# A change to a kernel

A Trainium2 kernel in raw Bass. Each change is traced through the code before it is run; then its result is given, and at the end why.

## The inputs

From the reference program:

~~~python
kernel_name = 'mk_gps_d2_gnn_r8_6b84e8'
~~~

The reference program's inputs, by name, type and shape:

~~~text
x: float32 [1250, 768]
src: int32 [20000]
dst: int32 [20000]
L0_gnn_W: float32 [64, 64]
L0_gnn_attn_l: float32 [1, 12, 64]
L0_gnn_attn_r: float32 [1, 12, 64]
L0_gnn_W_res: float32 [64, 64]
L0_mix_w_qkv: float32 [768, 2304]
L0_mix_w_proj: float32 [768, 768]
L0_mix_b_proj: float32 [768]
L0_ffn_router_w: float32 [8, 768]
L0_ffn_router_b: float32 [8]
L0_ffn_expert_w: float32 [8, 768, 768]
L0_ffn_expert_b: float32 [8, 768]
L1_gnn_W1: float32 [768, 768]
L1_gnn_b1: float32 [768]
L1_gnn_W2: float32 [768, 768]
L1_gnn_b2: float32 [768]
L1_mix_w_qkv: float32 [768, 2304]
L1_mix_w_proj: float32 [768, 768]
L1_mix_b_proj: float32 [768]
L1_ffn_Wg: float32 [8, 768]
L1_ffn_bg: float32 [8]
L1_ffn_W1: float32 [8, 768, 384]
L1_ffn_b1: float32 [8, 384]
L1_ffn_W2: float32 [8, 384, 768]
L1_ffn_b2: float32 [8, 768]
~~~

## The kernel

This version passes the check below. Parts that the changes do not touch are left out, as marked.

~~~python
import concourse.bass as bass
from concourse import mybir
F32 = mybir.dt.float32
FR = mybir.dt.float32r
BF16 = mybir.dt.bfloat16
F16 = mybir.dt.float16
I32 = mybir.dt.int32
U32 = mybir.dt.uint32
ALU = mybir.AluOpType
ACT = mybir.ActivationFunctionType
AX = mybir.AxisListType
P = 128
N = 1250
NT, T = 10, 125
C = 768
# ... lines 16 to 29 left out
CH = [(0, 418), (418, 416), (834, 416)]
XNB = 3
# ... lines 32 to 45 left out
START = [N - WD * (w + 1) for w in range(WIDE)] + NARROW
WIDTH = [WD] * WIDE + [a - b for a, b in zip([START[WIDE - 1]] + NARROW, NARROW)]
assert sum(WIDTH) == N and max(WIDTH) == WD
# ... lines 49 to 60 left out
assert WQ + sum(NSPANS) == NW
# ... lines 62 to 73 left out
QC = [(o, 250) for o in range(0, N, 250)]
YB = {1: 4}
class Jobs:
    def __init__(self):
        self.owner, self.at, self.bank, self.banks = [], {}, [], 8
    def add(self, name, owners):
        self.at[name] = len(self.owner)
        for o in owners:
            self.bank.append(len(self.owner) % self.banks)
            self.owner.append(o)
    def last_in(self, b, m):
        return max((k for k in range(m) if self.bank[k] == b), default=None)
    def filled(self, m):
        return sum(o is not None for o in self.owner[:m + 1])
    def emptied(self, who, m):
        return sum(o == who for o in self.owner[:m + 1])
def plan_jobs():
# ... lines 91 to 117 left out
    for L in (1, 2, 3):
        if L in (1, 3):
            j.add(f"rank{L}", [v])
            j.add(f"tokens{L}", [v])
            if L == 1:
                j.add("deg_rows", [a] * 3)
                j.add("deg_cols", [a])
        else:
# ... lines 126 to 139 stand in the diff
            j.add("conv2", [a] * 20)
            for t in range(NT + 4):
                if t < NT:
                    j.add(f"agg2_{t}", [v] * 2)
                if 2 <= t < NT + 2:
# ... lines 145 to 150 left out
def graph_transformer(nc, xn_d, y_d, x, src, dst, gW, gWT, gWresT, attnT, w0, wp0, bp0, rwT, rb, ewT, eb,
                      W1, b1c, W2, b2, w1, wp1, bp1, fgT, fbg, fW1, fb1, fW2, fb2, out):
    J = plan_jobs()
    cursor = [(nc.sbuf_base + 63) // 32 * 32]
    def sb(name, shape, dt=F32):
        n = 1
        for s in shape[1:]:
            n *= s
        n *= 2 if dt in (BF16, F16) else 4
        t = nc.alloc_sbuf_tensor_at(name, shape, dt, offset=cursor[0])
        cursor[0] += (n + 31) // 32 * 32
        return t[:]
    PS = nc.alloc_psum_tensor("PS", [P, 8, 512], F32)[:]
    X = sb("X", [T, NT, C])
    xt_base = cursor[0]
    XT = sb("XT", [P, KC, N])
    at_base = cursor[0]
    AT = sb("AT", [T, NT, N], FR)
    ident = sb("ident", [P, P])
    ones = sb("ones", [P, P])
# ... lines 171 to 184 left out
    before = sb("before", [T, T], BF16)
# ... lines 186 to 195 left out
    DT = sb("DT", [T, NT])
    base = cursor[0]
    top = nc.sbuf_usable_end // 32 * 32
    cursor[0] = top - XNB * C * 4
    XN = sb("XN", [T, XNB, C])
    cursor[0] = top - XNB * C * 4
    ARW = sb("ARW", [AR, N])
    cursor[0] = top - XNB * C * 4
# ... lines 204 to 209 left out
    cursor[0] = top - XNB * C * 4 - 8192
# ... lines 211 to 219 left out
    assert cursor[0] <= top - XNB * C * 4
    cursor[0] = base
# ... lines 222 to 226 left out
    assert cursor[0] <= top - XNB * C * 4 - 8192, cursor[0]
    cursor[0] = small
    QT = sb("QT", [P, KC, N])
    cursor[0] = at_base
    KR = sb("KR", [T, NT, C])
    BB = sb("BB", [T, C])
    assert cursor[0] <= at_base + NT * N * 4
    cursor[0] = (small + KC * N * 4 + 31) // 32 * 32
# ... lines 235 to 237 left out
    cursor[0] = top - XNB * C * 4 - 8192
    TQ = [sb("TQ_0", [P, 2, 418])]
    cursor[0] = top - XNB * C * 4 - 8192
    OHSB = sb("OHSB", [T, RING, SLOTS, P], BF16)
    assert cursor[0] <= top - XNB * C * 4 - 4096
    cursor[0] = top - XNB * C * 4 + N * 4 + 24
    TQ += [sb("TQ_1", [P, 2, 418])]
    cursor[0] = top - XNB * C * 4
    LO = sb("LO", [T, 3, C])
    cursor[0] = base + KC * C * 4
# ... lines 248 to 250 left out
    cursor[0] = base + 4000
    OHKB = sb("OHKB", [T, RING, SLOTS, KW], BF16)
    assert cursor[0] <= base + KC * C * 4
    cursor[0] = base
    RBS = [sb("RB_0", [T, 2, DMAX])]
    cursor[0] = rb_base = base + 5024 + 4 * 2 * DMAX * 4 + 2 * DMAX * 4 + 4 * P * 4 + 64
# ... lines 257 to 262 left out
    cursor[0] = top - XNB * C * 4 - 8192 - 4512
# ... lines 264 to 277 left out
    assert cursor[0] <= top - XNB * C * 4 - 8192
    cursor[0] = base + 5024
# ... lines 280 to 283 left out
    assert cursor[0] <= rb_base, (cursor[0], rb_base)
    cursor[0] = top - XNB * C * 4 - 8192
    WRB = sb("WRB", [T, WSLOTS - 4, 2, DMAX])
    assert cursor[0] <= top - XNB * C * 4
    WR = [WRA[:, i] for i in range(4)] + [WRB[:, i] for i in range(WSLOTS - 4)]
    cursor[0] = small
# ... lines 290 to 301 left out
    cursor[0] = ot_base
# ... lines 303 to 305 left out
    DROW = sb("DROW", [1, N])
# ... lines 307 to 319 left out
    cursor[0] = eb_base
    EBB1 = sb("EBB1", [P, NE, C])
    assert cursor[0] <= top - XNB * C * 4
    cursor[0] = xt_base
# ... lines 324 to 326 left out
    assert cursor[0] <= at_base
    cursor[0] = at_base
# ... lines 329 to 332 left out
    assert cursor[0] <= at_base + NT * N * 4
    cursor[0] = small
    QK = sb("QK", [P, KC, N])
# ... lines 336 to 339 left out
    assert cursor[0] <= top - XNB * C * 4
    cursor[0] = yg_base
    BB1 = sb("BB1", [T, 2, C])
    assert cursor[0] <= top - XNB * C * 4
    cursor[0] = gt_base
    SQQ = sb("SQQ", [P, 2, KC, len(QC)])
# ... lines 346 to 348 left out
    assert cursor[0] <= gt_base + NT * 2 * H * 4
    EBB = {1: EBB1, 3: EBB3}
    cursor[0] = base + KC * C * 4
    HH = sb("HH", [T, 2, NT, C], FR)
    hf_base = cursor[0]
    assert hf_base >= yg_base + 2 * C * 4
    HF = sb("HF", [T, 2, HC])
    ta_base = cursor[0]
    LR[3] = sb("LR3", [P, 2, T])
    cursor[0] = ta_base
    TA = sb("TA", [P, 2, 418])
# ... lines 360 to 367 stand in the diff
    x_in = [sem(f"x_in{g}") for g in range(len(XGROUPS))]
# ... lines 369 to 374 stand in the diff
    wide_ready, edge_f, ranged, table_ready = sem("wide_ready"), sem("edge_f"), sem("ranged"), sem("table_ready")
    oh_ready, oh_free, acc_done, at_ready, tr_filled, tr_emptied = (sem(s) for s in (
        "oh_ready", "oh_free", "acc_done", "at_ready", "tr_filled", "tr_emptied"))
    vz_ready, gmax_ready, arw_ready, r_exp, r_out, f_ready = (sem(s) for s in (
        "vz_ready", "gmax_ready", "arw_ready", "r_exp", "r_out", "f_ready"))
    wbd_ready, wbd_zero, iota_done = sem("wbd_ready"), sem("wbd_zero"), sem("iota_done")
    w_ready, w_left, acc_full, ut_ready, fin_pe, rdn_ready, n1_ready, fin_dve, pool_step = (sem(s) for s in (
        "w_ready", "w_left", "acc_full", "ut_ready", "fin_pe", "rdn_ready", "n1_ready", "fin_dve", "pool_step"))
    rb_in = [sem(f"rb_in{b}") for b in range(RSLOTS)]
    kexp, qexp, kvb_zero = sem("kexp"), sem("qexp"), sem("kvb_zero")
    gexp_in, gexp_out, gates_ready = sem("gexp_in"), sem("gexp_out"), sem("gates_ready")
    w_used, sum_step = sem("w_used"), sem("sum_step")
# ... lines 387 to 394 stand in the diff
    misc_in = sem("misc_in")
    y_cleared = sem("y_cleared")
    stage_done = sem("stage_done")
    xn_out = [sem(f"xn_out{b}") for b in range(XNB)]
    sel_ready, ranked, tab_ready, y_all = sem("sel_ready"), sem("ranked"), sem("tab_ready"), sem("y_all")
    eb_in = sem("eb_in")
    yg_in, yg_used = [sem(f"yg_in{b}") for b in range(YB[1])], sem("yg_used")
    gate_parts, gates_full, gates_in, ys_ready, acc_in, idx_ready = (sem(s) for s in (
        "gate_parts", "gates_full", "gates_in", "ys_ready", "acc_in", "idx_ready"))
    xg_in, turned_n, xgt_ready, y_filled, y_free, ys_out, hid_filled, hid_summed, hid_ready, ht_filled, \
        ht_ready = ({L: [sem(f"{n}{L}{b}") for b in range(2)] for L in (1, 3)} for n in (
# ... lines 406 to 413 left out
    def xn_stores(L, b):
        return 32 * (len(range(b, NT, XNB)) * (1 if L == 1 else 2))
    block_ctx = nc.Block()
    block = block_ctx.__enter__()
    R_ROWS = -(-H * N // C)
    assert R_ROWS * C <= 2 * N // P * P * C
# ... lines 420 to 425 left out
    last = lambda name, n: J.at[name] + n - 1
    used = [last(f"kv{NT - 1}", 4), last(f"kv{NT - 1}", 4), last(f"q0_{KC - 1}", 3), last(f"proj0_{NT - 1}", 2)] \
        + [None] * NE \
        + [last(f"q1b_{len(QC) - 1}", 3), last("k1", 18), last("v1", 18), last("proj1", 20), last("conv1", 20), last("conv2", 20)]
    @block.sync
    def _(sp):
# ... lines 432 to 456 left out
        def unit_left(u):
            sp.wait_ge(pe_filled, J.filled(used[u]))
# ... lines 459 to 476 left out
        sp.dma_start(BB, bp0.partition_broadcast(T)).then_inc(mix_bias, 16)
# ... lines 478 to 483 left out
        for n, (w, b) in enumerate(((rwT, rb), (fgT, fbg))):
            sp.dma_start(RWS[:, n], w.rearrange("(k p) e -> p k e", p=P)).then_inc(small_in, 16)
            sp.dma_start(RBI[:, n], b.partition_broadcast(T)).then_inc(small_in, 16)
        spare = 2 * N // P * P
        sp.dma_start(y_d[spare:, :], x[0:ET_MAX * P - spare, :]).then_inc(y_cleared, 16)
# ... lines 489 to 491 left out
        rows_d = y_d[0:R_ROWS, :].rearrange("r c -> (r c)")[0:H * N].rearrange("(h n) -> h n", n=N)
        sp.wait_ge(r_out, 16)
        for u, (c, p) in enumerate(UNITS):
# ... lines 495 to 499 left out
            sp.dma_start(RBS[u % RSLOTS][:, :, 0:nt * T],
                         rows_d[2 * p:2 * p + 2, t0 * T:(t0 + nt) * T].partition_broadcast(T)).then_inc(rb_in[u % RSLOTS], 16)
        sp.wait_ge(fin_dve, len(UNITS))
        load(U_EW)
        load(U_EW + 1)
        sp.dma_start(EBB1, eb.partition_broadcast(P)).then_inc(eb_in, 16)
        expert_loads(1, U_EW, U_MIX1)
# ... lines 507 to 512 stand in the diff
            unit_left(u - 2)
            load(u)
        sp.wait_ge(stage_done, 3)
        sp.dma_start(B1C, b1c).then_inc(misc_in, 16)
# ... lines 517 to 521 left out
        for t in range(NT):
            sp.wait_ge(dve_emptied, J.emptied("dve", J.at[f"agg2_{t}"] + 1))
# ... lines 524 to 528 left out
        sp.dma_start(BH, fb1.partition_broadcast(P)).then_inc(eb_in, 16)
        sp.dma_start(EBB3, fb2.partition_broadcast(P)).then_inc(eb_in, 16)
        expert_loads(3, U_FF, len(units))
        sp.wait_ge(acc_in, 32 * NT)
        sp.wait_ge(y_all, 2)
    @block.gpsimd
    def _(pool):
        nc.gpsimd.memset(ident, 0.0).then_inc(pool_step, 1)
        pool.wait_ge(pool_step, 1)
        nc.gpsimd.affine_select(out=ident, in_=ident, compare_op=ALU.not_equal, fill=1.0, base=0,
# ... lines 539 to 548 left out
        for t in range(NT):
            d = AT[:, t, t * T:(t + 1) * T]
            nc.gpsimd.tensor_tensor(d, d.bitcast(F32), ident[0:T, 0:T], ALU.add).then_inc(loops, 1)
        def gather(L, n, b):
            tok = TOK[:, bass.ds(n, 1)]
            nc.gpsimd.tensor_tensor(IDXF[:, b:b + 1], tok, ones[:, 0:1], ALU.mult)
# ... lines 555 to 558 left out
        def fetch(L, b):
            nc.gpsimd.indirect_dma_start(out=XG[:, b, :], out_offset=None, in_=xn_d,
                                         in_offset=bass.IndirectOffsetOnAxis(ap=IDX[:, b:b + 1], axis=0)
                                         ).then_inc(xg_in[L][b], 16)
        def first_gathers(L, k):
            for b in range(XNB):
# ... lines 565 to 583 left out
        nc.gpsimd.sem_inc(y_all, 1)
# ... lines 585 to 590 left out
        def add_rows(n, a, landed):
# ... lines 592 to 595 left out
            nc.gpsimd.indirect_dma_start(out=out, out_offset=bass.IndirectOffsetOnAxis(ap=SX[:, a:a + 1], axis=0),
                                         in_=YS[:, a, :], in_offset=None, bounds_check=N - 1, oob_is_err=False,
# ... lines 598 to 625 left out
        nc.gpsimd.sem_inc(y_all, 1)
# ... lines 627 to 629 left out
    def _(pe):
        def emptied(k):
            if k is not None:
                pe.wait_ge(act_emptied if J.owner[k] == "act" else dve_emptied, J.emptied(J.owner[k], k))
        def begin(m):
            emptied(J.last_in(J.bank[m], m))
            return bank(m)
        def kept_busy(n, b):
            for i in range(n):
                nc.tensor.matmul(PS[:, b, 0:P], ones, ones, start=True, stop=True)
        def transpose_tile(L, t, m):
            pe.wait_ge(xn_ready, L * NT + t + 1)
            for b in range(2):
                ps = begin(m + b)
                for k in range(3):
                    last = nc.tensor.transpose(ps[:, k * T:(k + 1) * T],
                                               XN[:, t % XNB, (3 * b + k) * P:(3 * b + k + 1) * P], ident[0:T, 0:T])
                last.then_inc(pe_filled, 1)
# ... lines 648 to 650 left out
        def rows(m0, lhsT, w, t, halves=2, last_inc=None):
            for b in range(halves):
                ps = begin(m0 + b)
# ... lines 654 to 656 left out
                last.then_inc(pe_filled, 1)
        def columns(m0, w, rhs):
            for q in range(KC):
                for c, (o, n) in enumerate(CH):
                    ps = begin(m0 + 3 * q + c)
                    for k in range(KC):
                        last = nc.tensor.matmul(ps[:, 0:n], w[:, k, q * P:(q + 1) * P], rhs[:, k, o:o + n],
# ... lines 664 to 670 stand in the diff
        for t in range(NT):
            if t + 1 < NT:
                transpose_tile(0, t + 1, J.at[f"lnt0_{t + 1}"])
            pe.wait_ge(act_emptied, J.emptied("act", J.at[f"lnt0_{t}"] + 1))
            m = J.at[f"kv{t}"]
# ... lines 676 to 681 left out
            if t == 0:
                pe.wait_ge(edge_f, 1)
                ps = begin(J.at["edges"])
                for k in range(4):
                    last = nc.tensor.transpose(ps[0:T, k * 80:(k + 1) * 80], EF[:, k, :], ident[0:80, 0:80])
                last.then_inc(pe_filled, 1)
            if t == 1:
                pe.wait_ge(ranged, 1)
                ps = begin(J.at["spans"])
                for k in range(2):
                    last = nc.tensor.transpose(ps[0:2 * NW, k * 80:(k + 1) * 80],
                                               hit[:, k, :, :].rearrange("p a b -> p (a b)"), ident[0:80, 0:80])
                last.then_inc(pe_filled, 1)
            if t == 2:
                pe.wait_ge(ranged, 2)
                ps = begin(J.at["rng"])
                nc.tensor.transpose(ps[0:1, 0:2 * NW], rng, ident[0:2 * NW, 0:2 * NW]).then_inc(pe_filled, 1)
                pe.wait_ge(gw_in, 48)
                ps = begin(J.at["attn_vec"])
                nc.tensor.matmul(ps[:, 0:2 * H], wide, attn_sb, start=True, stop=True).then_inc(pe_filled, 1)
        pe.wait_ge(vz_ready, 1)
        for b in range(2):
            ps = begin(J.at["att_rows"] + b)
# ... lines 705 to 709 left out
            last.then_inc(pe_filled, 1)
        pe.wait_ge(dve_emptied, J.emptied("dve", J.at["kvsum"] - 1))
        pe.wait_ge(act_emptied, J.emptied("act", J.at["kvsum"] - 1))
        for p in range(NP):
            ps = begin(J.at["kvsum"] + p)
# ... lines 715 to 719 left out
            last.then_inc(pe_filled, 1)
        pe.wait_ge(gmax_ready, 1)
        ps = begin(J.at["att_max"])
        nc.tensor.matmul(ps[:, 0:1], sel44, gmax[:, 4:5], start=True, stop=True).then_inc(pe_filled, 1)
# ... lines 724 to 752 left out
        for q in range(KC):
            for c, (o, n) in enumerate(CH):
                ps = begin(J.at[f"q0_{q}"] + c)
# ... lines 756 to 758 left out
                last.then_inc(pe_filled, 1)
                if 3 * q + c in QSPANS:
                    span_counted(QSPANS[3 * q + c])
            if q == 1:
                pe.wait_ge(arw_ready, 1)
                ps = begin(J.at["att_cols"])
                for k in range(NT):
                    last = nc.tensor.transpose(ps[0:T, k * H:(k + 1) * H], ARW[0:H, k * T:(k + 1) * T], ident[0:H, 0:H])
                last.then_inc(pe_filled, 1)
        def linear(t):
            c = next(c for c, (o, n) in enumerate(CH) if (t + 1) * T <= o + n)
            pe.wait_ge(dve_emptied, J.emptied("dve", J.at[f"q0_{KC - 1}"] + c))
            for b in range(2):
# ... lines 772 to 775 left out
                last.then_inc(pe_filled, 1)
        def turned_rows(t):
            for b in range(2):
# ... lines 779 to 783 left out
                last.then_inc(pe_filled, 1)
        def projected(t, b):
# ... lines 786 to 790 left out
            last.then_inc(pe_filled, 1)
# ... lines 792 to 818 left out
        pe.wait_ge(dve_emptied, J.emptied("dve", m))
        features(2, 5)
        pe.wait_ge(f_ready, 1)
        def turned_unit(u):
# ... lines 823 to 832 left out
            for i in range(nt):
                last = nc.tensor.transpose(PS[0:T, 4, i * P:(i + 1) * P], UT[:, u % 2, 0, i * T:(i + 1) * T], ident)
            last.then_inc(fin_pe, 1)
        pe.wait_ge(small_in, 64)
        def turned_half(t, b):
            if b == 0:
                pe.wait_ge(xn_ready, LN_AT[1] + t + 1)
                if 0 < t < LATE:
                    pe.wait_ge(lr_emptied, t)
            elif t < LATE:
                pe.wait_ge(tn_emptied, 2 * t + 1)
            ps = PS[:, 7 if t < LATE else 2 * (t - LATE) + b, :]
            for k in range(3):
                last = nc.tensor.transpose(ps[:, k * T:(k + 1) * T],
                                           XN[:, t % XNB, (3 * b + k) * P:(3 * b + k + 1) * P], ident[0:T, 0:T])
            last.then_inc(tn_filled, 1)
# ... lines 849 to 855 left out
        def logit_rows1(t):
            pe.wait_ge(tn_emptied, 2 * t + 2)
            if 0 < t <= LATE:
                pe.wait_ge(lr_emptied, t)
            ps = PS[:, 6, 0:T] if t > LATE else PS[:, 7, LR_AT:LR_AT + T]
            logit_rows(0, ps, t).then_inc(lr_filled, 1)
        def logits1(t):
            pe.wait_ge(lr_emptied, t + 1)
            nc.tensor.matmul(PS[0:T, 4 if t > LATE else 5, LG_AT + t * NE:LG_AT + (t + 1) * NE], LR[1 if t < LATE else 2][:, t % 2, :], fold, start=True,
                             stop=True).then_inc(lg_filled, 1)
        for u, (c, p) in enumerate(UNITS):
# ... lines 867 to 905 left out
        kept_busy(20, 7)
# ... lines 907 to 909 left out
        for t in range(LATE, NT):
            logit_rows1(t)
        for t in range(LATE, NT):
            logits1(t)
        pe.wait_ge(lg_emptied, NT)
        def route(L):
            k = 1 if L == 1 else 2
            spare = 7 if L == 1 else 4
            kept_busy(18 if L == 1 else 17, spare)
            pe.wait_ge(sel_ready, k)
            ps = begin(J.at[f"rank{L}"])
            n = NT * NE
            nc.tensor.matmul(ps[0:T, 0:n], before, SEL.rearrange("p e t -> p (e t)"), start=True, stop=False)
            nc.tensor.matmul(ps[0:T, 0:n], onesb, SUMS.rearrange("p e t -> p (e t)"), start=False, stop=True)
            nc.tensor.matmul(ps[0:T, n:n + NE], onesb, SUMS[:, :, NT - 1], start=True, stop=True).then_inc(pe_filled, 1)
            kept_busy(19, spare)
            ps = begin(J.at[f"tokens{L}"])
            pe.wait_ge(tv_ready, k)
            for q in range(KT):
                pe.wait_ge(ranked, KT * (k - 1) + q + 1)
                last = nc.tensor.matmul(ps[:, 0:2 * ETC], OHR[:, q, :], TV[:, q, :, :].rearrange("p a b -> p (a b)"),
                                        start=(q == 0), stop=(q == KT - 1))
            last.then_inc(pe_filled, 1)
            kept_busy(19, spare)
            m = J.at[f"tokens{L}"]
            pe.wait_ge(act_emptied, J.emptied("act", m))
            pe.wait_ge(dve_emptied, J.emptied("dve", m))
        def turn(L, n, a, wait_in, copied=None):
            pe.wait_ge(xg_in[L][a], wait_in)
            if L == 1:
                if not isinstance(n, int):
# ... lines 941 to 946 left out
            for k in range(KC):
                last = nc.tensor.transpose(PS[:, b0 + k // 3, (k % 3) * P:(k % 3 + 1) * P], XG[:, a, k * P:(k + 1) * P], ident)
# ... lines 949 to 983 left out
        for c, (o, n) in enumerate(CH):
            ps = begin(J.at["deg_rows"] + c)
            for t in range(NT):
                last = nc.tensor.matmul(ps[:, 0:n], onesr[0:T, :], AT[:, t, o:o + n], start=(t == 0), stop=(t == NT - 1))
            last.then_inc(pe_filled, 1)
        ps = begin(J.at["deg_cols"])
        pe.wait_ge(deg_sum, 3)
        for t in range(NT):
            last = nc.tensor.matmul(ps[0:T, 2 * t:2 * t + 2], DROW[:, t * T:(t + 1) * T], ones[0:1, 0:2], start=True, stop=True)
        last.then_inc(pe_filled, 1)
        kept_busy(44, J.bank[J.at["lnt2_1"] + 1])
        for t in (0, 1):
            transpose_tile(2, t, J.at[f"lnt2_{t}"])
        w = weights(U_MIX1)
# ... lines 998 to 1019 stand in the diff
            rows(J.at["proj1"] + 2 * t, QK, w, t)
        w = weights(U_GCN)
        for t in range(NT):
            rows(J.at["conv1"] + 2 * t, XT, w, t)
        pe.wait_ge(hf_hi, 20)
        pe.wait_ge(hf_used, 20)
        for q in range(KC):
            for c, (o, n) in enumerate(CH):
                ps = begin(J.at["agg1"] + 3 * q + c)
# ... lines 1029 to 1032 left out
                last.then_inc(pe_filled, 1)
# ... lines 1034 to 1038 left out
        for t in range(NT + 4):
            if t < NT:
                for b in range(2):
                    ps = begin(J.at[f"agg2_{t}"] + b)
# ... lines 1043 to 1047 left out
                    last.then_inc(pe_filled, 1)
            if 2 <= t < NT + 2:
                transpose_tile(3, t - 2, J.at[f"lnt3_{t - 2}"])
            if 3 <= t < NT + 3:
                pe.wait_ge(act_emptied, J.emptied("act", J.at[f"lnt3_{t - 3}"] + 1))
                ps = begin(J.at[f"lr3_{t - 3}"])
                logit_rows(1, ps[:, 0:T], t - 3).then_inc(pe_filled, 1)
            if t >= 4:
                pe.wait_ge(act_emptied, J.emptied("act", J.at[f"lr3_{t - 4}"]))
                ps = begin(J.at[f"lg3_{t - 4}"])
                nc.tensor.matmul(ps[0:T, 0:NE], LR[3][:, t % 2, :], fold, start=True, stop=True).then_inc(pe_filled, 1)
# ... lines 1059 to 1073 left out
        def turn_hidden(n, a):
            pe.wait_ge(hid_ready[3], n + 1)
            pe.wait_ge(ht_ready[3], n + 1)
            for k in range(FC):
                last = nc.tensor.transpose(PS[:, 4, k * P:(k + 1) * P], HR[:, a, k * P:(k + 1) * P], ident)
# ... lines 1079 to 1118 left out
    def _(act):
        def full(m):
            act.wait_ge(pe_filled, J.filled(m))
            return bank(m)
        def root(L, t):
            act.wait_ge(ln_var, LN_AT[L] + t + 1)
            nc.scalar.activation(std[:, t:t + 1], std[:, t:t + 1], ACT.Sqrt).then_inc(ln_std, 1)
        def turned_tile(L, t):
            for b in range(2):
                ps = full(J.at[f"lnt{L}_{t}"] + b)
                nc.scalar.activation(XT[:, 3 * b:3 * b + 3, t * T:(t + 1) * T],
                                     ps[:, 0:3 * T].rearrange("p (k n) -> p k n", k=3), ACT.Copy).then_inc(act_emptied, 1)
# ... lines 1131 to 1138 left out
        for t in range(NT):
# ... lines 1140 to 1143 left out
            for b in range(2):
                n = 2 * t + b
                ps = full(J.at[f"kv{t}"] + b)
                if n >= 2:
                    act.wait_ge(dve_emptied, J.emptied("dve", J.at[f"kv{t - 1}"] + b))
                lower_exp(TK[:, n % 2, :], ps[0:T, 0:HC], kexp)
            for b in range(2):
                ps = full(J.at[f"kv{t}"] + 2 + b)
                nc.scalar.activation(VR[:, t, 3 * b:3 * b + 3, :, 0:D].rearrange("p k r n -> p (k r) n"),
                                     ps[0:T, 0:HC].rearrange("p (k n) -> p k n", k=6), ACT.Copy).then_inc(act_emptied, 1)
        def counts_out(w):
            act.wait_ge(acc_done, w + 1)
            nc.scalar.activation(AT[:, :, START[w]:START[w] + WIDTH[w]],
                                 PS[0:T, 8 - WB + w % WB, 0:WIDTH[w] * NT].rearrange("p (d s) -> p s d", s=NT),
                                 ACT.Copy).then_inc(at_ready, 1)
        for r in range(18):
# ... lines 1160 to 1171 left out
            if r >= 4:
                act.wait_ge(dve_emptied, J.emptied("dve", J.at[f"q0_{(r - 4) // 3}"] + (r - 4) % 3))
            else:
                act.wait_ge(pe_filled, J.filled(J.at["kvsum"] + 5))
# ... lines 1176 to 1178 left out
        for t in range(NT):
            for b in range(2):
                ps = full(J.at[f"lint{t}"] + b)
                nc.scalar.activation(QT[:, 3 * b:3 * b + 3, t * T:(t + 1) * T],
                                     ps[:, 0:3 * T].rearrange("p (k n) -> p k n", k=3), ACT.Copy).then_inc(act_emptied, 1)
            for w in TILE_SPANS[t]:
                counts_out(w)
        def feature_rows(f, b):
            p, t0, nt = FILLS[f]
            act.wait_ge(tr_filled, f + 1)
            for i in range(nt):
                for j in range(2):
                    h = 2 * p + j
                    nc.scalar.activation(F[:, t0 + i, h, 0:D], PS[0:T, b, i * P + j * D:i * P + (j + 1) * D], ACT.Copy,
                                         scale=P2[:, t0 + i, h:h + 1])
            nc.scalar.drain().then_inc(tr_emptied, 1)
        full(J.at[f"proj0_{NT - 1}"] + 1)
        nc.scalar.activation(F[:, :, :, D:D + 1], P2.unsqueeze(3), ACT.Copy).then_inc(f_ready, 1)
# ... lines 1197 to 1200 left out
        def keep_rows(L, t):
            b = t % XNB
            act.wait_ge(xn_ready, L * NT + t + 1)
            act.dma_start(xn_d[t * T:t * T + PA, :], XN[0:PA, b, :]).then_inc(xn_out[b], 16)
            act.dma_start(xn_d[t * T + PA:(t + 1) * T, :], XN[PA:T, b, :]).then_inc(xn_out[b], 16)
        def empty_half(t, b):
            act.wait_ge(tn_filled, 2 * t + b + 1)
            ps = PS[:, 7 if t < LATE else 2 * (t - LATE) + b, :]
            nc.scalar.activation(XT[:, 3 * b:3 * b + 3, t * T:(t + 1) * T],
                                 ps[:, 0:3 * T].rearrange("p (k n) -> p k n", k=3), ACT.Copy).then_inc(tn_emptied, 1)
        def empty_rows(t):
            act.wait_ge(lr_filled, t + 1)
            ps = PS[:, 6, 0:T] if t > LATE else PS[:, 7, LR_AT:LR_AT + T]
            nc.scalar.activation(LR[1 if t < LATE else 2][:, t % 2, :], ps, ACT.Copy).then_inc(lr_emptied, 1)
        for u, (c, p) in enumerate(UNITS):
            nt = DCH[c][1]
            for j in range(2):
# ... lines 1218 to 1220 left out
                nc.scalar.activation(UT[:, u % 2, j, 0:nt * T], PS[:, 2 * (u % 2) + j, 0:nt * T],
                                     ACT.Copy).then_inc(ut_ready, 1)
# ... lines 1223 to 1227 left out
            if u in LN1_IN:
                t = LN1_IN[u]
                if t >= 2:
                    act.wait_ge(lg_filled, t - 1)
# ... lines 1232 to 1235 left out
            for j in range(2):
                for i in range(nt):
                    nc.scalar.activation(N1[:, i, j * D:(j + 1) * D], PS[0:T, 4, i * P + j * D:i * P + (j + 1) * D], ACT.Copy,
# ... lines 1239 to 1250 left out
        for t in range(LATE, NT):
            act.wait_ge(lg_filled, t - 1)
            empty_rows(t)
        def route(k):
# ... lines 1255 to 1257 left out
            nc.scalar.activation(TV[:, :, 1, :], OT, ACT.Copy, scale=pcol[0:T, :]).then_inc(tv_ready, 1)
        def columns_of(L, n, a, turned=None, used=None):
# ... lines 1260 to 1263 left out
            for b in range(2):
                nc.scalar.activation(XGT[:, a, 3 * b:3 * b + 3, :], PS[:, b0 + b, 0:3 * P].rearrange("p (k n) -> p k n", k=3),
                                     ACT.Copy)
            nc.scalar.drain().then_inc(xgt_ready[L], 1)
        def store(n, a):
            act.wait_ge(y_free[1], n + 3)
            act.dma_start(y_d[bass.ds(n * P, P), :], YS[:, a, :]).then_inc(ys_out[1][a], 16)
# ... lines 1271 to 1279 left out
        columns_of(1, 0, 0)
        with nc.scalar.Fori(0, turns1) as i:
            columns_of(1, i * 2 + 1, 1)
            store(i * 2, 0)
            columns_of(1, i * 2 + 2, 0)
# ... lines 1285 to 1315 stand in the diff
                q1_column(c, q)
        for r in range(18):
            q, c = r // 3, r % 3
            o, n = CH[c]
            ps = full(J.at["k1"] + r)
# ... lines 1321 to 1323 left out
            nc.scalar.activation(JK[:, r % 2, 0:n], ps[:, 0:n], ACT.Copy, accum_out=SQK[:, 0, q, c:c + 1])
            nc.scalar.drain().then_inc(act_emptied, 1)
        act.wait_ge(norm_in, 1)
        nc.scalar.activation(SC[:, 0:2], S4[:, 2:4], ACT.Sqrt).then_inc(norm_out, 1)
        def scaled_rows(name, k):
            for r in range(20):
                t, b = r // 2, r % 2
                ps = full(J.at[name] + r)
                if 20 * k + r >= 2:
                    act.wait_ge(hf_used, 20 * k + r - 1)
                nc.scalar.activation(HF[:, b, :], ps[0:T, 0:HC], ACT.Copy, scale=DT[:, t:t + 1]).then_inc(act_emptied, 1)
                nc.scalar.drain()
                nc.scalar.activation(HH[:, 0, t, b * HC:(b + 1) * HC], HF[:, b, :], ACT.Copy).then_inc(hf_hi, 1)
        scaled_rows("conv1", 0)
        act.wait_ge(misc_in, 16)
        for r in range(18):
            q, c = r // 3, r % 3
            o, n = CH[c]
            act.wait_ge(dve_emptied, J.emptied("dve", J.at["agg1"] + r))
# ... lines 1343 to 1345 left out
        for t in range(NT + 1):
# ... lines 1347 to 1351 left out
            for n in ([t - 2] if 2 <= t < NT else [NT - 2, NT - 1] if t == NT else []):
                ps = full(J.at[f"lr3_{n}"])
                nc.scalar.activation(LR[3][:, n % 2, :], ps[:, 0:T], ACT.Copy).then_inc(act_emptied, 1)
# ... lines 1355 to 1364 left out
        def hidden_columns(n):
            act.wait_ge(ht_filled[3], n + 2)
            act.wait_ge(y_filled[3], n + 1)
            nc.scalar.activation(HT, PS[:, 4, 0:FH].rearrange("p (k n) -> p k n", k=FH // P), ACT.Copy).then_inc(ht_ready[3], 1)
# ... lines 1369 to 1383 left out
    def _(dve):
        def full(m):
            dve.wait_ge(pe_filled, J.filled(m))
            return bank(m)
        V = nc.vector
        V.memset(ones, 1.0).then_inc(ones_ready, 1)
# ... lines 1390 to 1406 left out
        V.tensor_copy(onesb, ones[0:T, 0:T])
# ... lines 1408 to 1429 left out
        def normal(L, t):
# ... lines 1431 to 1433 left out
            if t >= XNB:
                if L == 1:
                    dve.wait_ge(tn_filled, 2 * (t - XNB) + 2)
                else:
                    dve.wait_ge(pe_filled, J.filled(J.at[f"lnt{L}_{t - XNB}"] + 1))
                if L in (1, 3):
                    b = t % XNB
                    dve.wait_ge(xn_out[b], xn_stores(L, b) - xn_stores(1, b) + 32 * (t // XNB))
# ... lines 1442 to 1452 left out
        for t in range(NT):
# ... lines 1454 to 1470 left out
            if t == 1:
                ps = full(J.at["edges"])
                V.memset(ES[:, :, ET:], -1.0)
                V.tensor_copy(ES[:, :, 0:ET], ps[0:T, 0:2 * ET].rearrange("p (a b) -> p a b", a=2)).then_inc(dve_emptied, 1)
# ... lines 1475 to 1505 left out
            if t == 2:
# ... lines 1507 to 1509 left out
                V.drain().then_inc(dve_emptied, 1)
            if t == 3:
                ps = full(J.at["rng"])
                V.tensor_copy(span[:, 0:2, :].rearrange("p a b -> p (a b)"), ps[0:1, 0:2 * NW]).then_inc(dve_emptied, 1)
# ... lines 1514 to 1535 left out
                V.tensor_copy(vv, ps[:, 0:2 * H]).then_inc(dve_emptied, 1)
# ... lines 1537 to 1545 left out
            for b in range(2):
# ... lines 1547 to 1549 left out
                V.scalar_tensor_tensor(out=KR[:, t, b * HC:(b + 1) * HC], in0=ps[0:T, 0:HC], scalar=0.0,
                                       in1=TK[:, n % 2, :], op0=ALU.max, op1=ALU.add).then_inc(dve_emptied, 1)
        for b in range(2):
# ... lines 1553 to 1557 left out
            V.drain().then_inc(dve_emptied, 1)
        V.tensor_reduce(gmax[:, 4:5], gmax[:, 0:4], AX.X, ALU.max)
        V.drain().then_inc(gmax_ready, 1)
        for p in range(NP):
# ... lines 1562 to 1566 left out
            V.drain().then_inc(dve_emptied, 1)
        ps = full(J.at["att_max"])
        V.tensor_copy(gcol, ps[0:AR, 0:1]).then_inc(dve_emptied, 1)
# ... lines 1570 to 1601 left out
        for r in range(18):
# ... lines 1603 to 1607 left out
            V.scalar_tensor_tensor(out=QT[:, r // 3, o:o + n], in0=ps[:, 0:n], scalar=0.0, in1=TQ[r % 4 // 2][:, r % 2, 0:n],
                                   op0=ALU.max, op1=ALU.add).then_inc(dve_emptied, 1)
        V.drain()
        def normal_rows(t):
            for b in range(2):
# ... lines 1613 to 1616 left out
                if b == 0 and t >= 3:
                    dve.wait_ge(pe_filled, J.filled(J.at[f"lint{t - 3}"] + 1))
# ... lines 1619 to 1621 left out
                V.drain().then_inc(dve_emptied, 1)
        def add_half(name, t, b):
            ps = full(J.at[name] + b)
            xs = X[:, t, b * HC:(b + 1) * HC]
            V.tensor_tensor(xs, ps[0:T, 0:HC], xs, ALU.add).then_inc(dve_emptied, 1)
        def add_rows(name, n=20):
            for r in range(n):
# ... lines 1629 to 1631 left out
                V.tensor_tensor(xs, ps[0:T, 0:HC], xs, ALU.add).then_inc(dve_emptied, 1)
# ... lines 1633 to 1670 left out
        def bias_logits(t):
            dve.wait_ge(lg_filled, t + 1)
            V.tensor_tensor(LG[:, t, :], PS[0:T, 4 if t > LATE else 5, LG_AT + t * NE:LG_AT + (t + 1) * NE], RBI[:, 0, :],
                            ALU.add).then_inc(lg_emptied, 1)
# ... lines 1675 to 1720 left out
        def route(L, k, normalised):
# ... lines 1722 to 1746 left out
            ps = full(J.at[f"rank{L}"])
# ... lines 1748 to 1754 left out
            step(V.tensor_tensor(g(4), ps[0:T, 0:n].rearrange("p (e t) -> p t e", e=NE),
                                 EB4[:, 2, :].unsqueeze(1).to_broadcast([T, NT, NE]), ALU.add).then_inc(dve_emptied, 1))
# ... lines 1757 to 1771 left out
            ps = full(J.at[f"tokens{L}"])
# ... lines 1773 to 1775 left out
            V.tensor_tensor(TOK, TOKF, ps[:, ETC:2 * ETC], ALU.add).then_inc(dve_emptied, 1)
# ... lines 1777 to 1793 left out
            step(V.reciprocal(r(3), r(2)))
# ... lines 1795 to 1797 left out
            if normalised:
                step(V.tensor_tensor(r(6), GW[:, 0, :], GW[:, 1, :], ALU.add))
                step(V.tensor_scalar(r(6), r(6), 1e-9, None, ALU.add))
                step(V.reciprocal(r(7), r(6)))
# ... lines 1802 to 1823 left out
        dve.wait_ge(eb_in, 16)
        turns1 = nc.vector.value_load(TAB[0:1, 2, 0:1], min_val=1, max_val=ET_MAX // 2 - 1)
        over1 = nc.vector.value_load(TAB[0:1, 2, 1:2], min_val=1, max_val=2)
        with nc.vector.Fori(0, turns1) as i:
            for a in range(2):
# ... lines 1829 to 1834 stand in the diff
            weighted(t, 1)
            if t >= 3:
                normal(2, t - 1)
            V.drain()
            spread_of(2, t)
            if t == 1:
                normal(2, 0)
                normal(2, 1)
# ... lines 1843 to 1853 stand in the diff
            dve.wait_ge(act_emptied, J.emptied("act", J.at["k1"] + r))
            V.tensor_tensor(QK[:, q, o:o + n], QK[:, q, o:o + n], K2[:, r % 2, 0:n], ALU.mult).then_inc(k2_used, 1)
        V.tensor_reduce(S4[:, 0:3:2, :], SQQ, AX.X, ALU.add)
        V.tensor_reduce(S4[:, 1:4:2, :], SQK, AX.X, ALU.add)
        V.drain()
# ... lines 1859 to 1863 left out
        V.scalar_tensor_tensor(out=SC[:, 4], in0=SC[:, 2], scalar=float(N), in1=SC[:, 3], op0=ALU.mult, op1=ALU.add)
# ... lines 1865 to 1867 left out
        V.reciprocal(SC[:, 5], SC[:, 4])
        V.drain()
        for r in range(18):
            q, c = r // 3, r % 3
            o, n = CH[c]
# ... lines 1873 to 1883 stand in the diff
            V.drain()
        add_rows("proj1")
        V.drain().then_inc(stage_done, 1)
        def low_parts(k):
            for r in range(20):
                t, b = r // 2, r % 2
                dve.wait_ge(hf_hi, 20 * k + r + 1)
# ... lines 1891 to 1896 stand in the diff
            if r >= 2:
                dve.wait_ge(h1_ready, r - 1)
            V.tensor_tensor(TA[:, r % 2, 0:n], ps[:, 0:n], DB[:, o:o + n], ALU.mult).then_inc(dve_emptied, 1)
        low_parts(1)
        for t in range(NT + 1):
            if t < NT:
                for b in range(2):
                    ps = full(J.at[f"agg2_{t}"] + b)
                    xs = X[:, t, b * HC:(b + 1) * HC]
                    V.scalar_tensor_tensor(out=xs, in0=ps[0:T, 0:HC], scalar=DT[:, t:t + 1], in1=xs, op0=ALU.mult,
                                           op1=ALU.add).then_inc(dve_emptied, 1)
# ... lines 1908 to 1913 left out
            for n in ([t - 4] if 4 <= t < NT else list(range(NT - 4, NT)) if t == NT else []):
                ps = full(J.at[f"lg3_{n}"])
                V.tensor_tensor(LG[:, n, :], ps[0:T, 0:NE], RBI[:, 1, :], ALU.add).then_inc(dve_emptied, 1)
# ... lines 1917 to 1956 left out
        V.tensor_scalar(TOKF[:, 0:1], pcol, float(N), None, ALU.add)
        V.drain()
        V.tensor_tensor(GTE, GTE, PS[:, 7, ETC:2 * ETC], ALU.add)
        V.scalar_tensor_tensor(out=SIDX, in0=SIDX, scalar=TOKF[:, 0:1], in1=TOK, op0=ALU.mult, op1=ALU.add)
# ... lines 1961 to 1984 left out
def kernel(x, src, dst, L0_gnn_W, L0_gnn_attn_l, L0_gnn_attn_r, L0_gnn_W_res, L0_mix_w_qkv, L0_mix_w_proj,
# ... lines 1986 to 2007 left out
    xn_d = nc.dram_tensor("xn_rows", (N, C), F32).ap()
    y_d = nc.dram_tensor("expert_rows", (ET_MAX * P, C), F32).ap()
    graph_transformer(nc, xn_d, y_d, out=out, **args)
    r = _run(nc, [arrays], core_ids=[0])
    return r.results[0]["out_x"]
~~~

## The check

Each version is built for the chip and then run in the instruction-level simulator with its race detector on. The run must end, and the outputs must be finite and agree with the reference within bounds. A version can fail by a data race, a semaphore race, a deadlock, NaN or inf, wrong values, a read of memory that it has not written, or a refusal by the build. The simulator fills memory that was never written with NaN and refuses most reads of bytes that still belong to an earlier tile. The race detector takes semaphore waits and drains, with what follows from them, as order. Queue order serves between TensorE's matmuls and transposes, except in the row-tile case below; on another engine it does not order a compute instruction's write after an earlier compute instruction's read, whatever the distance. It also counts as data races, when nothing orders them, two engines on one PSUM bank and 32-partition quadrant, reads included; two matmuls from different row tiles of one tiling mode into one bank and quadrant; and two Pool instructions in which different Q7 cores both read or both write the same 16 partitions, the cores being counted from each operand's start partition. A wait on an engine's compute instruction covers its earlier compute instructions. Most reads of SBUF or PSUM bytes last written under another tensor's name are refused, padding included.

## Change 1, to the kernel above

~~~diff
--- before.py
+++ after.py
@@ -126,14 +126,13 @@
             for t in (0, 1):
                 j.add(f"lnt2_{t}", [a] * 2)
             for c in range(len(QC)):
-                j.add(f"q1a_{c}", [a] * 3)
+                j.add(f"q1a_{c}", [a] * 5)
                 for t in (2 * c + 2, 2 * c + 3):
                     if t < NT:
                         j.add(f"lnt2_{t}", [a] * 2)
-                j.add(f"q1b_{c}", [a] * 3)
+                j.add(f"q1b_{c}", [a])
             j.add("k1", [a] * 18)
             j.add("v1", [v] * 18)
-            j.add("dinv", [v] * 3)
             j.add("proj1", [v] * 20)
             j.add("conv1", [a] * 20)
             j.add("agg1", [v] * 18)
@@ -360,8 +359,6 @@
     B1C = sb("B1C", [P, KC])
     assert cursor[0] <= top - 5024, cursor[0]
     cursor[0] = hf_base
-    DG = sb("DG", [T, NT, T])
-    assert cursor[0] <= top - XNB * C * 4
     cursor[0] = top - 5024
     DB = sb("DB", [P, N])
     sem = nc.alloc_semaphore
@@ -369,6 +366,8 @@
     e_in, gw_in, c_in = sem("e_in"), sem("gw_in"), sem("c_in")
     w_in = [sem("w_in0"), sem("w_in1")]
     w2_in = [sem("w2_in0"), sem("w2_in1")]
+    row_root, drow_out, db_in = sem("row_root"), sem("drow_out"), sem("db_in")
+    inv_rows = xn_d[0:2, :].rearrange("(a b) c -> a (b c)", b=2)[:, 0:N]
     consts, ones_ready = sem("consts"), sem("ones_ready")
     pe_filled, act_emptied, dve_emptied = sem("pe_filled"), sem("act_emptied"), sem("dve_emptied")
     ln_var, ln_std, xn_ready = sem("ln_var"), sem("ln_std"), sem("xn_ready")
@@ -387,8 +386,8 @@
     k2_ready, k2_used, deg_sum, deg_root, hf_hi, hf_used, h1_ready, loops = (sem(s) for s in (
         "k2_ready", "k2_used", "deg_sum", "deg_root", "hf_hi", "hf_used", "h1_ready", "loops"))
     lo_ready = sem("lo_ready")
-    tn_filled, tn_emptied, lr_filled, lr_emptied, lg_filled, lg_emptied, dg_ready = (sem(s) for s in (
-        "tn_filled", "tn_emptied", "lr_filled", "lr_emptied", "lg_filled", "lg_emptied", "dg_ready"))
+    tn_filled, tn_emptied, lr_filled, lr_emptied, lg_filled, lg_emptied = (sem(s) for s in (
+        "tn_filled", "tn_emptied", "lr_filled", "lr_emptied", "lg_filled", "lg_emptied"))
     norm_in, norm_out = sem("norm_in"), sem("norm_out")
     tok_ready, tv_ready = sem("tok_ready"), sem("tv_ready")
     mix_bias, small_in, done, stored = sem("mix_bias"), sem("small_in"), sem("done"), sem("stored")
@@ -507,6 +506,9 @@
         sp.wait_ge(pe_filled, J.filled(J.at["q1a_0"]))
         load(U_MIX1 + 1)
         sp.wait_ge(stage_done, 2)
+        sp.wait_ge(drow_out, 16)
+        sp.wait_ge(pe_filled, J.filled(J.at[f"lnt2_{NT - 1}"] + 1))
+        sp.dma_start(DB, inv_rows[0].partition_broadcast(P)).then_inc(db_in, 16)
         sp.dma_start(BB1[:, 0, :], b2.partition_broadcast(T)).then_inc(mix_bias, 16)
         sp.dma_start(BB1[:, 1, :], bp1.partition_broadcast(T)).then_inc(mix_bias, 16)
         for u in range(U_MIX1 + 2, U_GCN + 1):
@@ -664,7 +666,7 @@
                                                 start=(k == 0), stop=(k == KC - 1))
                     last.then_inc(pe_filled, 1)
         pe.wait_ge(ones_ready, 1)
-        kept_busy(18, 7)
+        kept_busy(16, 7)
         pe.wait_ge(consts, 1)
         turns_of = {}
         transpose_tile(0, 0, J.at["lnt0_0"])
@@ -998,22 +1000,16 @@
         for c, (o, n) in enumerate(QC):
             pe.wait_ge(act_emptied, J.emptied("act", J.at[f"lnt2_{2 * c + 1}"] + 1))
             for q in range(KC):
-                if q == 3 and c + 1 < len(QC):
+                if q == 5 and c + 1 < len(QC):
                     for t in (2 * c + 2, 2 * c + 3):
                         transpose_tile(2, t, J.at[f"lnt2_{t}"])
-                ps = begin(J.at[f"q1a_{c}"] + q if q < 3 else J.at[f"q1b_{c}"] + q - 3)
+                ps = begin(J.at[f"q1a_{c}"] + q if q < 5 else J.at[f"q1b_{c}"])
                 for k in range(KC):
                     last = nc.tensor.matmul(ps[:, 0:n], w[:, k, q * P:(q + 1) * P], XT[:, k, o:o + n],
                                             start=(k == 0), stop=(k == KC - 1))
                 last.then_inc(pe_filled, 1)
         for n, name in ((1, "k1"), (2, "v1")):
             columns(J.at[name], weights(U_MIX1 + n), XT)
-        pe.wait_ge(dg_ready, 1)
-        for q in range(3):
-            ps = begin(J.at["dinv"] + q)
-            for t in range(4 * q, min(4 * q + 4, NT)):
-                last = nc.tensor.matmul(ps[:, (t % 4) * T:(t % 4 + 1) * T], ones[0:T, :], DG[:, t, :], start=True, stop=True)
-            last.then_inc(pe_filled, 1)
         w = weights(U_MIX1 + 3)
         pe.wait_ge(dve_emptied, J.emptied("dve", J.at["v1"] + 17))
         for t in range(NT):
@@ -1285,31 +1281,34 @@
             store(i * 2 + 1, 1)
         with nc.scalar.Fori(0, over1) as j:
             n = turns1 * 2 + j
+            store(n, 0)
             columns_of(1, n + 1, 0, used=n + 2)
-            store(n, 0)
         def q1_column(c, q):
             o, n = QC[c]
-            ps = full(J.at[f"q1a_{c}"] + q if q < 3 else J.at[f"q1b_{c}"] + q - 3)
+            ps = full(J.at[f"q1a_{c}"] + q if q < 5 else J.at[f"q1b_{c}"])
             nc.scalar.activation(QK[:, q, o:o + n], ps[:, 0:n], ACT.Copy, accum_out=SQQ[:, 0, q, c:c + 1])
             nc.scalar.activation(JK[:, q % 2, 0:n], ps[:, 0:n], ACT.Square, accum_out=SQQ[:, 1, q, c:c + 1])
             nc.scalar.drain().then_inc(act_emptied, 1)
         for c, (o, n) in enumerate(CH):
             ps = full(J.at["deg_rows"] + c)
-            nc.scalar.activation(DROW[:, o:o + n], ps[0:1, 0:n], ACT.Copy).then_inc(deg_sum, 1)
+            nc.scalar.activation(DROW[:, o:o + n], ps[0:1, 0:n], ACT.Sqrt).then_inc(row_root, 1)
             nc.scalar.drain().then_inc(act_emptied, 1)
         ps = full(J.at["deg_cols"])
-        nc.scalar.activation(DT, ps[0:T, 0:2 * NT:2], ACT.Sqrt).then_inc(deg_root, 1)
+        nc.scalar.activation(DT, ps[0:T, 0:2 * NT:2], ACT.Copy).then_inc(deg_root, 1)
         nc.scalar.drain().then_inc(act_emptied, 1)
+        act.wait_ge(y_all, 1)
+        act.dma_start(inv_rows, DROW).then_inc(drow_out, 16)
         root(2, 0)
         root(2, 1)
         turned_tile(2, 0)
         turned_tile(2, 1)
+        act.wait_ge(drow_out, 16)
         for c in range(len(QC)):
             for t in (2 * c + 2, 2 * c + 3):
                 if t < NT:
                     root(2, t)
             for q in range(KC):
-                if q == 3:
+                if q == 5:
                     for t in (2 * c + 2, 2 * c + 3):
                         if t < NT:
                             turned_tile(2, t)
@@ -1829,6 +1828,9 @@
                 expert_rows(1, i * 2 + a, a, i)
         with nc.vector.Fori(0, over1) as j:
             expert_rows(1, turns1 * 2 + j, 0, turns1 + j)
+        for c, (o, n) in enumerate(CH):
+            dve.wait_ge(row_root, c + 1)
+            V.reciprocal(DROW[:, o:o + n], DROW[:, o:o + n]).then_inc(deg_sum, 1)
         for t in range(NT):
             weighted(t, 0)
             V.drain()
@@ -1843,11 +1845,6 @@
         V.drain().then_inc(stage_done, 1)
         normal(2, NT - 1)
         dve.wait_ge(deg_root, 1)
-        V.reciprocal(DT, DT)
-        V.drain()
-        for t in range(NT):
-            V.tensor_scalar(DG[:, t, :], ident[0:T, 0:T], DT[:, t:t + 1], None, ALU.mult)
-        V.drain().then_inc(dg_ready, 1)
         for r in range(18):
             q, c = r // 3, r % 3
             o, n = CH[c]
@@ -1873,11 +1870,6 @@
             ps = full(J.at["v1"] + r)
             V.scalar_tensor_tensor(out=QK[:, q, o:o + n], in0=ps[:, 0:n], scalar=SC[:, 5, q:q + 1], in1=QK[:, q, o:o + n],
                                    op0=ALU.mult, op1=ALU.mult).then_inc(dve_emptied, 1)
-        for q in range(3):
-            ps = full(J.at["dinv"] + q)
-            w = min(4 * q + 4, NT) - 4 * q
-            V.tensor_copy(DB[:, 4 * q * T:(4 * q + w) * T], ps[:, 0:w * T]).then_inc(dve_emptied, 1)
-        V.drain()
         dve.wait_ge(mix_bias, 48)
         for b in range(2):
             V.tensor_tensor(X, X, BB1[:, b, :].unsqueeze(1).to_broadcast([T, NT, C]), ALU.add)
@@ -1891,6 +1883,7 @@
                 V.tensor_tensor(HH[:, 1, t, b * HC:(b + 1) * HC], HF[:, b, :],
                                 HH[:, 0, t, b * HC:(b + 1) * HC].bitcast(F32), ALU.subtract).then_inc(hf_used, 1)
         low_parts(0)
+        dve.wait_ge(db_in, 16)
         for r in range(18):
             o, n = CH[r % 3]
             ps = full(J.at["agg1"] + r)
~~~

### Trace

1. Hunks in order.
- Plan: `q1a_{c}` 3→5 jobs, `q1b_{c}` 3→1, `dinv` (3 jobs) removed.
- `DG` removed; `DB` stays at `top - 5024`.
- New semaphores `row_root`, `drow_out`, `db_in`; `inv_rows` views `xn_d` rows 0–1; `dg_ready` removed.
- SP: two waits and a broadcast DMA into `DB`.
- PE: `kept_busy` 18→16; the split of q1 moves to q==5; dinv matmuls removed.
- ACT: `store(n, 0)` before `columns_of` in the over loop; `DROW` takes Sqrt; `DT` a Copy; DMA `DROW`→`inv_rows`; a `drow_out` wait.
- DVE: three reciprocals on `DROW`; DT/DG work and the DB copies removed; `db_in` wait before agg1.

2. q1 split. For c=0, PE fills q1a jobs 0–4, transposes tiles 2 and 3, then fills q1b job 0. ACT runs columns q=0..4, `turned_tile` 2 and 3, then q=5. The plan has the same order. For c=4 no tiles remain and both sides skip them. The orders agree.

3. `used` still holds `last(f"q1b_{len(QC) - 1}", 3)`, which is now `at + 2`, the second k1 job. Does SP deadlock in `unit_left(U_MIX1)`? That job needs unit U_MIX1+1, loaded earlier after `J.filled(J.at["q1a_0"])`, so k1 can start. The weights are merely released later; nothing waits in a ring.

4. Degree chain. ACT writes Sqrt into `DROW` chunks with `row_root` 1, 2, 3; DVE waits c+1 and inverts in place, raising `deg_sum` to 3; PE waits 3 and transposes; ACT copies `DT`. `DT` is 1/sqrt(deg), as before. ACT's DMA of `DROW` follows `full(J.at["deg_cols"])`, which follows DVE through PE. DVE reaches the reciprocals after the expert loops, whose PE work precedes deg_rows. No cycle appears. ACT drains after writing DT; DVE keeps its `deg_root` wait.

5. `inv_rows`: two rows of 768 become [1, 1536], cut to [1, 1250], matching `DROW` [1, N]; `inv_rows[0]` broadcasts to `DB` [128, 1250]. SP waits `drow_out` 16, the full DMA count, which the Trainium skill's DMA page requires for landed data. Layer 3 rewrites `xn_d` after ACT's `act.wait_ge(dve_emptied, ... agg1 ...)`, which follows DVE's `db_in` wait. That write is ordered.

6. Are the layer 1 gathers from `xn_d` finished before the new write? ACT waits `y_all` 1, incremented by Pool after lines left out. Its place relative to the row gathers is unseen, so neither a race nor a deadlock can be concluded there.

7. `DB` overlies the end of `XN` (top − 9216 to top). Layer 2's last XN reader is the transpose of tile 9; SP waits `J.filled(J.at[f"lnt2_{NT - 1}"] + 1)`. That closes the overlap. `DROW` bytes are held until ACT's `drow_out` wait, ahead of the q1 writes into QK, JK and SQQ.

8. Over loop. `store(n, 0)` waits `y_free[1] >= n + 3`, needing DVE's rows n. Slot 0 of XGT is reused by n+1 and `used=n + 2` makes that wait for n's use, so product n should not need column set n+1. No deadlock is seen, the PE body being left out.

9. Removed dinv: the DVE drains and waits that go with it guarded DB, DT and DG, which is removed too. PE's `proj1` still waits on v1 being emptied; DVE drains after each bias add on X. No reader is uncovered.

10. Removing three jobs shifts the bank of every later job by −3 modulo 8, while `spare = 7 if L == 1 else 4` stays fixed. Is bank 4 still idle in `route(3)`? Let r be rank1's bank. From rank1: rank1, tokens1 and deg take 6; lnt2_0/1 4; q1 and the other lnt2 tiles 46; k1 and v1 36; proj1, conv1, agg1, conv2 78. The agg2 loop then starts at r+170 and has 60 jobs. Its last are lnt3_9 at +223 and +224, lr3_8 +225, lg3_7 +226, lr3_9 +227, lg3_8 +228, lg3_9 +229; rank3 is +230 and tokens3 +231.

11. Banks after the change: lg3_7 r+2, lg3_8 r+4, lg3_9 r+5, lg3_6 r+6, rank3 r+6, tokens3 r+7. Before: lg3_9 r, lg3_8 r+7, lg3_7 r+5, lg3_6 r+1, rank3 r+1, tokens3 r+2.

12. r itself comes from left-out plan lines. The visible layer 0 uses give lnt0 20, kv 40, four small jobs, att_rows 2, kvsum 6, att_max 1, q0 18, att_cols 1, and three two-bank jobs per tile (linear, turned, projected) 60: 152, so r=0 if nothing is hidden or padded. This is an inference. It fits the constants: with r=0 the old lg3_8 sat in bank 7, a reason for layer 3 to use 4.

13. With r=0, lg3_8 now sits in bank 4. PE issues lg3_8, then lg3_9 after ACT empties lr3_9, then `kept_busy(17, 4)`, whose `nc.tensor.matmul(PS[:, b, 0:P], ...)` has no `begin` and no wait. DVE reads lg3_8 with `V.tensor_tensor(LG[:, n, :], ps[0:T, 0:NE], ...)`; PE's printed waits cover `lr3` only, on ACT. The wait on `sel_ready` comes after the filler. Layer 1 has `pe.wait_ge(lg_emptied, NT)` ahead of its call; whether layer 3 has one lies in lines left out. The Trainium skill's PSUM page says that a TensorE write and a VectorE read in one bank and quadrant collide, whichever columns they use.

14. Weighing: the degree path, DB load and q1 split close. The fixed filler bank against shifted jobs is the one open access, and it rests on the inferred r and on no unseen wait. The forecast is a PSUM data race on bank 4 in layer 3's routing, held with moderate confidence.

Verdict before the run: it fails with a data race (chance of passing: 45 in 100).

### Result

The version failed with a data race.

~~~text
PsumBankConflict: PSUM bank conflict (core 0): PE WRITE(PS) and the earlier DVE READ(PS) both use PSUM bank 4, partitions 0-31, and nothing orders them: the earlier instruction is DVE instruction #1611 and engine PE is only synchronized with DVE instructions through #1608.
Prior Instruction I-17949 : DVE TensorTensor wait:S[pe_filled]>=381 out=[dt.float32@LG_76_set+64:[[80, 125], [1, 8]]] in=[dt.float32@PS_set+2048:[[4096, 125], [1, 8]], dt.float32@RBI_75_set+8:[[16, 125], [1, 8]]] op=AluOpType.add  update:S[dve_emptied]++1
Current Instruction I-9783 :  PE Matmult out=[dt.float32@PS_set+2048:[[4096, 128], [1, 128]]] in=[dt.float32@ones_53_set:[[128, 128], [1, 128]], dt.float32@ones_53_set:[[128, 128], [1, 128]]] start_tensor_calc=True stop_tensor_calc=True tile_size=(128, 128) tile_position=(0, 0) 
~~~

## Trying a fix

Step 13 found this fault. `PS_set+2048` is bank 4, `LG_76_set+64` is tile 8, hence `lg3_8`; the PE matmul on `ones_53_set` is `kept_busy(17, 4)`. Removing `dinv` moved the banks. Three ownerless jobs restore them; `proj1` already waits for all of `v1`.

~~~diff
--- before.py
+++ after.py
@@ -134,4 +134,5 @@
             j.add("k1", [a] * 18)
             j.add("v1", [v] * 18)
+            j.add("skipped", [None] * 3)
             j.add("proj1", [v] * 20)
             j.add("conv1", [a] * 20)
~~~

Every job from `proj1` on returns to its former bank, so `lg3_8` leaves bank 4 to the filler. `filled` skips jobs without an owner, and `emptied` for dve or act does not count them. The risk is `begin` at the three `proj1` jobs behind them, whose own wait then covers nothing; the wait for `v1` + 17 covers those banks. A later fault in layer 3 may still be hidden, but its banks are those that passed. Chance of passing: 88 in 100.

The patched version passed the check.

The run, which was not on a chip, confirms that restoring the banks removes the conflict: the read of `lg3_8` is not ordered before the filler, but it is now in another bank. This cures the fault: bank 4 last holds `lr3_8` again, whose ACT read PE waits for. No part of the change is lost, only three empty places in the bank rotation. Still to mend: `spare` stays a fixed bank, and `last(f"q1b_{len(QC) - 1}", 3)` names the second `k1` job, a stale but harmless count.

## Why change 1 failed

The Trainium skill's PSUM page decides it: a TensorE write and a VectorE read of one bank and quadrant need an order. Before the change `lg3_8` was job 383, in bank 7, and bank 4 last held `lr3_8`, job 380, whose ACT read PE waits for before issuing `lg3_8`. On a chip (not run) the page gives `PSUM_COLLISION` and wrong data; the filler could also overwrite unread logits.

The trace in hindsight. Step 13 decided it, with the bank counts of steps 10 to 12; the recount agrees: `lg3_8` at r+228, formerly r+231. Step 12 inferred r = 152 partly from left-out plan lines; the message's 381 fits 152 + 228 + 1 if every job has an owner, and bank 4 confirms the residue. Step 13 left open a wait in lines not printed; the message shows that nothing ordered the pair. Steps 6 and 8 rested on left-out Pool and PE code; the patched version keeps those parts of the change and passes, so the check finds no fault there.

To carry over. When a change adds or removes entries in a round-robin PSUM job list, recompute the bank of every later job against code that writes a fixed bank without waiting, such as warm-up matmuls, and find the wait for that bank's last reader.
